# A change to a kernel

A Trainium2 kernel in raw Bass. Each change is traced through the code before it is run; then its result is given, and at the end why.

## The inputs

The reference program's inputs, by name, type and shape:

~~~text
x: float32 [2, 1024, 256]
ctx_1024: float32 [2, 154, 256]
L0_xattn_Wq: float32 [256, 256]
L0_xattn_b_q: float32 [256]
L0_xattn_Wk: float32 [256, 256]
L0_xattn_b_k: float32 [256]
L0_xattn_Wv: float32 [256, 256]
L0_xattn_b_v: float32 [256]
L0_xattn_Wo: float32 [256, 256]
L0_xattn_b_o: float32 [256]
L0_ffn_fast_b: float32 [16, 16]
L0_ffn_w_fc: float32 [1024, 256]
L0_ffn_w_proj: float32 [256, 1024]
L0_ffn_u: float32 [1024, 16]
L0_ffn_v: float32 [16, 256]
L0_ffn_gate: float32 []
L1_xattn_wq_w: float32 [256, 256]
L1_xattn_wk_w: float32 [256, 256]
L1_xattn_wv_w: float32 [256, 256]
L1_xattn_dense_w: float32 [256, 256]
L1_xattn_wq_b: float32 [256]
L1_xattn_wk_b: float32 [256]
L1_xattn_wv_b: float32 [256]
L1_xattn_dense_b: float32 [256]
L1_ffn_w_queries: float32 [256, 256]
L1_ffn_keys: float32 [4, 128, 2, 32]
L1_ffn_down_embed: float32 [4096, 256]
L1_ffn_up_embed: float32 [4096, 256]
L1_ffn_w_gate: float32 [512, 256]
L1_ffn_w_up: float32 [512, 256]
L1_ffn_w_down: float32 [256, 512]
L2_xattn_Wq: float32 [256, 256]
L2_xattn_Wk: float32 [256, 256]
L2_xattn_Wv: float32 [256, 256]
L2_xattn_Wo: float32 [256, 256]
L2_ffn_gate_weight: float32 [8, 256]
L2_ffn_w_gate: float32 [8, 128, 256]
L2_ffn_w_up: float32 [8, 128, 256]
L2_ffn_w_down: float32 [8, 256, 128]
L2_ffn_ws_gate: float32 [256, 256]
L2_ffn_ws_up: float32 [256, 256]
L2_ffn_ws_down: float32 [256, 256]
L3_xattn_Wq: float32 [256, 256]
L3_xattn_bq: float32 [256]
L3_xattn_Wk: float32 [256, 256]
L3_xattn_bk: float32 [256]
L3_xattn_Wv: float32 [256, 256]
L3_xattn_bv: float32 [256]
L3_xattn_Wo: float32 [256, 256]
L3_xattn_bo: float32 [256]
L3_ffn_Wg: float32 [256, 8]
L3_ffn_We: float32 [8, 256, 256]
L3_ffn_be: float32 [8, 256]
~~~

## The kernel

This version passes the check below. Parts that the changes do not touch are left out, as marked.

~~~python
from contextlib import ExitStack
import concourse.bass as bass
import numpy as np
from concourse import mybir
FP, BF, U32 = mybir.dt.float32, mybir.dt.bfloat16, mybir.dt.uint32
ALU, ACT, AX = mybir.AluOpType, mybir.ActivationFunctionType, mybir.AxisListType
P = 128
STOP = None
B, T, D = 2, 1024, 256
S = 154
H, DH = 16, 16
KT = D // P
NCH, CH = 4, 512
TI = CH // P
SR = S - P
SP_ = 160
G4 = 4
EPS = 1e-5
HID0, RANK = 1024, 16
NKEY, TOPK, PH, NEXP1, INTER = 128, 8, 4, 4096, 512
E2, M2 = 8, 10
E3 = 8
U = SP_ // 16
EXT = T + SP_
TOPC = 6
RING, GRP = 20, 4
NG = PH * TOPK // GRP
Q_PARTS, K_PARTS = (0, 0, 0, 1, 1, 1, 2), (0, 1, 2, 0, 1, 2, 0)
NB = len(Q_PARTS)
MROW = NB * DH
SWAP = [lane ^ 1 for lane in range(32)]
MAX_UNITS = [(i, h, min(h + 6, H)) for i in range(TI) for h in range(0, H, 6)]
NU = len(MAX_UNITS)
STEPS = dict(kv=(2, 0, 2), attn1=(1, 3, 2, 0, 2, 1, 1), attn2=(1, 3, 2, 0, 2, 1, 1), ffn1=(1, 0, 0, 1, 0, 2, 2), ffn2=(2, (0, 1, 1, 0, 1, 2, 0, 1, 1, 0), 0, 3, 2))
TERN_ROWS = {1: range(0, 4), 2: range(4, 8), 3: range(8, 10)}
ATTN_PACK = dict(wq=KT * D, wk=KT * D, wv=KT * D, wo=KT * D, bq=2, bk=2, bv=D, bo=D)
CORR_PACK = ATTN_PACK
# ... lines 38 to 41 left out
CONST_PACK = dict(ident=P, mask8=8, padrow=1, iota8=8, selh=2 * 32, valid=SP_)
LATE_PACK = dict(iota=T, ctxr=KT * B * SP_)
ROPE_PACK = dict(cos=T, sin=T)
def columns(pack):
    at, out = 0, {}
    for name, n in pack.items():
        out[name] = slice(at, at + n)
        at += n
    return out, at
# ... lines 51 to 65 left out
def build(nc, io, stop=None):
# ... lines 67 to 69 left out
    def instance(n):
        return sum(p[0] == phases[n][0] for p in phases[:n])
    def next_front(n):
        f = sum(m <= n for m in fronts)
        if f >= len(fronts):
            return None
        m = fronts[f]
        kind, b, _ = phases[n]
        if phases[m][0] == "ffn3" and phases[m - 1][0] == "out3":
            return f if kind == "out3" and b == 1 else None
        return f if n == (fronts[f - 1] if f else 0) else None
    def is_tail(n):
        f = next_front(n)
        return f is not None and phases[fronts[f]][2] == phases[n][2]
    def stack_of(n):
        return n + 1 if n + 1 < len(phases) and phases[n + 1][0] == "attn" else None
    def stacks_before(f):
        return sum(phases[m][0] == "attn" for m in fronts[:f])
    ctx = ExitStack()
    with ctx:
        def sb(name, shape, dt=FP):
            return ctx.enter_context(nc.sbuf_tensor(name, shape, dt))
        def sem(name):
            return ctx.enter_context(nc.semaphore(name))
# ... lines 94 to 96 left out
        xt = sb("xt", [P, KT, CH])
# ... lines 98 to 100 left out
        AC, AN = columns(ATTN_PACK)
        CC, CN = columns(CORR_PACK)
# ... lines 103 to 105 left out
        F3, F3N = columns(FFN3_PACK)
        KC, KN = columns(CONST_PACK)
# ... lines 108 to 111 left out
        wf = sb("wf", [P, max(4096, F1N, F2N, F3N)])
# ... lines 113 to 120 left out
        psum = ctx.enter_context(nc.psum_tensor("psum", [P, 8, 512], FP))
        scrq = nc.dram_tensor("scr_queries", (3, D, CH), BF).ap()
        scrk = nc.dram_tensor("scr_keys", (3, D, B * SP_), BF).ap()
        scr1 = nc.dram_tensor("scr_corr", (4, P, T + 16), FP).ap()
        scr2 = nc.dram_tensor("scr_roll", (B, H, 2 * T), FP).ap()
        scrv = nc.dram_tensor("scr_v", (B, SP_, D), FP).ap()
        def bank(i):
            return psum[:, i, :]
# ... lines 129 to 134 left out
        def w(name, kt=KT, where=wattn, cols=AC):
            return where[:, cols[name]].rearrange("p (k n) -> p k n", k=kt)
        def keys(b):
            at = b * H * SP_ // 2
            return bufB[:, at:at + H * SP_ // 2].bitcast(BF).rearrange("p (h k) -> p h k", h=H)
        VA_AT = H * SP_
        QS_AT = VA_AT + 4 * 512
        QP_AT = QS_AT + H * CH // 2
        queries = bufB[:, QS_AT:QP_AT].bitcast(BF).rearrange("p (h n) -> p h n", h=H)
        qparts = bufB[:, QP_AT:QP_AT + 3 * CH].bitcast(BF).rearrange("p (z g n) -> p z g n", z=3, g=2)
        def vmain(b):
            return bufB[:, VA_AT + b * 512:VA_AT + (b + 1) * 512]
        def vrest(b):
            at = VA_AT + 1024 + b * 512
            return bufB[:, at:at + 512].rearrange("p (g n) -> p g n", g=G4)
# ... lines 150 to 154 left out
        fr_var, fr_std, fr_xn, fr_tp, fr_ev = (sem(s) for s in ("fr_var", "fr_std", "fr_xn", "fr_tp", "fr_ev"))
# ... lines 156 to 172 left out
        f3_lg, f3_ls, f3_ex, f3_gt, f3_gp, f3_gs, f3_b, f3_y, f3_x = (
            sem(s) for s in ("f3_lg", "f3_ls", "f3_ex", "f3_gt", "f3_gp", "f3_gs", "f3_b", "f3_y", "f3_x"))
# ... lines 175 to 183 left out
        def normed(f):
            kind, _, c = phases[fronts[f]]
            return xg[c % 3] if kind == "ffn1" else xa
        def enter(eng, me, n):
            if n:
                for e, s in ends.items():
                    if e != me:
                        eng.wait_ge(s, n)
        def leave(eng, me):
            eng.drain().then_inc(ends[me], 1)
        def after_phase(kind, layer):
            name = f"attn{layer or 1}" if kind == "attn" else kind
            return STEPS[name][-1] if name in STEPS else 0
        class Gather:
            def __init__(self):
                self.named = self.taken = 0
            def take(self, count):
                first = self.taken
                self.taken = min(self.named, first + count)
                return range(first, self.taken)
            def rest(self, c):
                return self.take(max(0, (c + 1) * TI * NG - self.taken))
        class Own:
            def __init__(self, eng, s):
                self.eng, self.s, self.n = eng, s, 0
            def mark(self, ins):
                self.n += 1
                ins.then_inc(self.s, 1)
            def wait(self):
                self.eng.wait_ge(self.s, self.n)
            def link(self, ins):
                self.mark(ins)
                self.wait()
        def A(at, n):
            return bufA[:, at:at + n]
# ... lines 219 to 242 left out
        def f0(name):
            return raw0[:, F0[name]]
        def w1(name, kt=KT):
            return w(name, kt, wf, F1)
# ... lines 247 to 264 left out
        def w2(name, kt=KT):
            return w(name, kt, wf, F2)
# ... lines 267 to 274 left out
        def w3(name, kt=KT):
            return w(name, kt, wf, F3)
# ... lines 277 to 285 left out
        gatet = A(512, 512)
# ... lines 287 to 297 left out
        def kst(b, g):
            return bufB[:, (2 * b + g) * U * P:(2 * b + g + 1) * U * P].rearrange("p (u n) -> p u n", u=U)
        def vst(b, g):
            at = 4 * U * P + (2 * b + g) * U * P
            return bufB[:, at:at + U * P].rearrange("p (u n) -> p u n", u=U)
        def roll(a):
            at = 2400 + a * (T + SP_) if a < 2 else (a - 2) * (T + SP_)
            return A(at, T + SP_)
        @block.tensor
        def _(eng):
            mm = eng.matmul
            def front(f):
                if f is None:
                    return
                eng.wait_ge(fr_xn, TI * (f + 1))
                if f:
                    eng.wait_ge(fr_ev, KT * f)
                if stacks_before(f):
                    eng.wait_ge(sk_p, stacks_before(f))
                for kt in range(KT):
                    for i in range(TI):
                        ins = eng.transpose(psum[:, 6 + kt, i * P:(i + 1) * P], normed(f)[:, i, kt * P:(kt + 1) * P], ident)
                    ins.then_inc(fr_tp, 1)
            def stack(n):
                if n is None:
                    return
                f = front_of[n]
                eng.wait_ge(fr_ev, KT * (f + 1))
                for g in range(2):
                    for kt in range(KT):
                        ins = mm(bank(6 + g), w("wq")[:, kt, g * P:(g + 1) * P], xt[:, kt, :], start=kt == 0, stop=kt == KT - 1)
                ins.then_inc(sk_q, 1)
            def kv(n, layer):
# ... lines 331 to 340 left out
                for b in range(B):
                    o = psum[:, 4 + b, 0:D]
                    for kt in range(KT):
                        mm(o, ctxt[:, kt, b * S:b * S + P], w("wv")[:, kt, :], start=kt == 0, stop=False)
                    mm(o, valid[:, 0:P], bias, start=False, stop=True)
                    for j in range(4):
                        o = psum[32 * j:32 * j + SR, 4 + b, D:2 * D]
                        for kt in range(KT):
                            mm(o, ctxt[:, kt, b * S + P:(b + 1) * S], w("wv")[:, kt, :], start=kt == 0, stop=False)
                        ins = mm(o, valid[:, 0:SR], bias, start=False, stop=True)
                ins.then_inc(kv_v, 1)
                if n == 0:
                    front(0)
                stack(stack_of(n))
            def attn(n, layer, c):
# ... lines 356 to 359 left out
                for u, (i, h0, h1) in enumerate(MAX_UNITS):
# ... lines 361 to 363 left out
                    for h in range(h0, h1):
                        z, at = (h - h0) // 3, (h - h0) % 3 * S
                        ins = mm(psum[:, pair + z, at:at + S], queries[0:MROW, h, i * P:(i + 1) * P], keys(b)[0:MROW, h, 0:S],
                                 start=True, stop=True)
                    ins.then_inc(at_p1, 1)
                eng.wait_ge(at_mx, NU * (k + 1))
# ... lines 370 to 374 left out
                def weigh(G):
                    eng.wait_ge(at_ex, 12 * k + 3 * G + 3)
                    if G:
                        eng.wait_ge(at_ou, 4 * k + G)
                    p = probs[G % 2]
                    mm(bank(5), vrest(b)[:, G, :], p[:, 4, :], start=True, stop=False, skip_group_check=True)
                    for j in range(4):
                        h = 4 * G + j
                        ins = mm(psum[32 * j:32 * j + 32, 5, :], vmain(b)[:, h * 32:h * 32 + 32], p[:, j, :],
                                 start=False, stop=True, skip_group_check=True)
                    ins.then_inc(at_pv, 1)
                for G in range(G4):
                    for a in range(2):
                        if G:
                            eng.wait_ge(at_ex, 12 * k + 3 * (G - 1) + a + 1)
                        for z in range(2):
                            ins = mm(bank(2 * a + z), keys(b)[0:MROW + 1, 4 * G + 2 * a + z, 0:P],
                                     queries[0:MROW + 1, 4 * G + 2 * a + z, :], start=True, stop=True)
                        ins.then_inc(at_s2, 1)
                    if G:
                        eng.wait_ge(at_ex, 12 * k + 3 * G)
                    for j in range(4):
                        ins = mm(psum[32 * j:32 * j + 32, 4, :], keys(b)[0:MROW + 1, 4 * G + j, P:SP_],
                                 queries[0:MROW + 1, 4 * G + j, :], start=True, stop=True, skip_group_check=True)
                    ins.then_inc(at_s2, 1)
                    if G:
                        weigh(G - 1)
                    if G == 0 and not is_tail(n):
                        front(next_front(n))
                    if G == 1:
                        stack(stack_of(n))
# ... lines 406 to 417 left out
                for i in range(TI):
# ... lines 419 to 421 left out
                    if layer == 1:
                        ins = mm(psum[:, i, 0:D], valid[:, 0:P], wattn[0:1, AC["bo"]], start=False, stop=True)
                    ins.then_inc(at_wo, 1)
                if is_tail(n):
                    front(next_front(n))
            def tern(n):
                enter(eng, "pe", n)
                eng.wait_ge(ld_f0, 16)
                eng.wait_ge(tn_w, 1)
                mm(psum[0:RANK, 0, 0:D], f0("fbt")[0:RANK, :], f0("v")[0:RANK, :], start=True, stop=True).then_inc(tn_z, 1)
                eng.wait_ge(tn_zs, 1)
                for m in range(8):
                    if m >= 2:
                        eng.wait_ge(tn_nat, m - 1)
                    mm(psum[:, 1 + m % 2, 0:D], utg[0:RANK, m * P:(m + 1) * P], lowv[0:RANK, :],
                       start=True, stop=True).then_inc(tn_u, 1)
                eng.wait_ge(tn_nat, 8)
                for t in range(8):
# ... lines 440 to 451 left out
            def ffn0(n, c):
# ... lines 453 to 455 left out
                for m in range(8):
# ... lines 457 to 460 left out
                    ins.then_inc(f0_h, 1)
                front(next_front(n))
                stack(stack_of(n))
                eng.wait_ge(f0_sq, 8 * k + 8)
# ... lines 465 to 470 left out
            def ffn1(n, c):
# ... lines 472 to 480 left out
                def similarities(i):
                    if i >= 2:
                        eng.wait_ge(f1_tk, 4 * k + i - 1)
                    for p in range(2):
                        ins = mm(bank(2 * (i % 2) + p), q1[:, p, i * P:(i + 1) * P], w1("keys")[:, p, :], start=True, stop=True)
                    ins.then_inc(f1_sim, 1)
                similarities(0)
                similarities(1)
                for m in range(4):
# ... lines 490 to 495 left out
                    if m < 2:
                        similarities(m + 2)
                front(next_front(n))
                stack(stack_of(n))
                eng.wait_ge(f1_tk, 4 * k + 4)
# ... lines 501 to 505 left out
            def ffn2(n, c):
# ... lines 507 to 513 left out
                                 start=kt == 0, stop=kt == KT - 1)
                ins.then_inc(f2_lg, 1)
                gu = w2("gu").rearrange("p k (m r n) -> p k m r n", m=M2, r=2)
                for m in range(M2):
                    if m >= 2:
                        eng.wait_ge(f2_hm, M2 * k + m - 1)
                    for r in range(2):
                        for kt in range(KT):
                            ins = mm(bank(2 * (m % 2) + r), gu[:, kt, m, r, :], x[:, kt, :], start=kt == 0, stop=kt == KT - 1)
                    ins.then_inc(f2_g, 1)
                front(next_front(n))
                stack(stack_of(n))
                eng.wait_ge(f2_hm, M2 * (k + 1))
                down = w2("down", M2)
                for y in range(TI * 9):
                    i, e = y // 9, y % 9
                    if y >= 5:
                        eng.wait_ge(f2_x, TI * 9 * k + y - 4)
                    ms = (8, 9) if e == 8 else (e,)
                    for m in ms:
                        ins = mm(psum[:, y % 5, 0:D], hm2[:, m, i * P:(i + 1) * P], down[:, m, :], start=m == ms[0], stop=m == ms[-1])
                    ins.then_inc(f2_y, 1)
            def ffn3(n, c):
                k, x = instance(n), xt
                enter(eng, "pe", n)
                eng.wait_ge(ld_f3, 16)
                eng.wait_ge(fr_ev, KT * (front_of[n] + 1))
                for i in range(TI):
                    for kt in range(KT):
                        ins = mm(psum[:, 5, i * E3:(i + 1) * E3], x[:, kt, i * P:(i + 1) * P], w3("gate")[:, kt, :],
                                 start=kt == 0, stop=kt == KT - 1)
                ins.then_inc(f3_lg, 1)
                for y in range(TI * 4):
                    i, e = y // 4, y % 4
                    if y >= 4:
                        eng.wait_ge(f3_x, TI * 4 * k + y - 3)
                    for kt in range(KT):
                        ins = mm(bank(y % 4), x[:, kt, i * P:(i + 1) * P], w3("we")[:, kt, e * 512:(e + 1) * 512],
                                 start=kt == 0, stop=kt == KT - 1)
                    ins.then_inc(f3_y, 1)
                    if y == 3:
                        eng.wait_ge(f3_gt, k + 1)
                        for t in range(TI):
                            ins = eng.transpose(psum[0:E3, 4, t * P:(t + 1) * P], gate3[:, t * E3:(t + 1) * E3], ident)
                        ins.then_inc(f3_gp, 1)
                front(next_front(n))
                eng.wait_ge(f3_gs, k + 1)
                for i in range(TI):
                    ins = mm(psum[:, 4 + i // 2, (i % 2) * D:(i % 2 + 1) * D], gatet[0:E3, i * P:(i + 1) * P],
                             wf[0:E3, F3["be"]], start=True, stop=True)
                ins.then_inc(f3_b, 1)
            def kv3(n):
                enter(eng, "pe", n)
                eng.wait_ge(ld_attn, 16 * 4)
                eng.wait_ge(ld_late, 16)
                for g in range(2):
                    for kt in range(KT):
                        ins = mm(psum[:, g, 0:B * S], w("wk", KT, wattn, CC)[:, kt, g * P:(g + 1) * P], ctxt[:, kt, :],
                                 start=kt == 0, stop=kt == KT - 1)
                ins.then_inc(k3_k, 1)
                for b in range(B):
                    for r, (a, z) in enumerate(((0, P), (P, SP_))):
                        o = psum[0:z - a, 2 + b, r * D:(r + 1) * D]
                        for kt in range(KT):
                            mm(o, ctxr[:, kt, b * SP_ + a:b * SP_ + z], w("wv", KT, wattn, CC)[:, kt, :], start=kt == 0, stop=False)
                        ins = mm(o, valid[:, a:z], wattn[0:1, CC["bv"]], start=False, stop=True)
                ins.then_inc(k3_v, 1)
            def q3(n, c):
                k, x = instance(n), xt
                enter(eng, "pe", n)
                eng.wait_ge(fr_ev, KT * (front_of[n] + 1))
                for g in range(2):
                    for kt in range(KT):
                        ins = mm(bank(g), w("wq", KT, wattn, CC)[:, kt, g * P:(g + 1) * P], x[:, kt, :], start=kt == 0, stop=kt == KT - 1)
                ins.then_inc(q3_q, 1)
                front(next_front(n))
            def top(b):
                eng.wait_ge(co_rd, 32 * (b + 1))
                for g in range(2):
                    for N in range(2):
                        ins = mm(psum[0:32, 6 + N, :], selh[:, g, :], c2[2 * b + g][:, N * 512:(N + 1) * 512], start=g == 0, stop=g == 1,
                                 skip_group_check=True)
                ins.then_inc(co_m, 1)
            def corr(n, b):
                enter(eng, "pe", n)
                if b:
                    top(b - 1)
                for g in range(2):
                    for N in range(2):
                        for u in range(U):
                            ins = mm(bank(2 * g + N), kst(b, g)[:, u, :], qx[:, g, 16 * u + N * 512:16 * u + N * 512 + 512],
                                     start=u == 0, stop=u == U - 1)
                    ins.then_inc(co_c, 1)
            def out3(n, b):
                enter(eng, "pe", n)
                eng.wait_ge(tp_rd, 32 * (b + 1))
                for g in range(2):
# ... lines 611 to 616 left out
                    if g == 0 and b < B - 1:
                        top(b + 1)
                front(next_front(n))
                eng.wait_ge(o3_s, 4 * b + 4)
                for i in range(8):
# ... lines 622 to 633 left out
        def _(eng):
            act = eng.activation
            own = Own(eng, own_act)
            def front(f):
                if f is None:
                    return
                for kt in range(KT):
                    eng.wait_ge(fr_tp, KT * f + kt + 1)
                    act(xt[:, kt, :], bank(6 + kt), ACT.Copy).then_inc(fr_ev, 1)
            def stack(n):
                if n is None or phases[n][1] == 2:
                    return
                eng.wait_ge(sk_q, instance(n) + 1)
                eng.wait_ge(kv_wr, 16 * (phases[n][1] + 1))
                for g in range(2):
                    act(qf[:, g, :], bank(6 + g), ACT.Identity, bias=bqs[:, g:g + 1], scale=0.25).then_inc(sk_f, 1)
                    act(qparts[:, 0, g, :], bank(6 + g), ACT.Identity, bias=bqs[:, g:g + 1], scale=0.25).then_inc(sk_f, 1)
            gather = Gather()
            def gather_steps(groups):
                for g in groups:
                    eng.wait_ge(f1_dot, g + 1)
                    if g >= 4:
                        eng.wait_ge(f1_acc, g - 3)
                    act(thalf[:, g % 4, :], dots[:, g % 4, :], ACT.Tanh, scale=0.5).then_inc(f1_th, 1)
            def deviation(f):
                if f is None:
                    return
                kind, layer, c = phases[fronts[f]]
                if (kind, layer) == ("attn", 2):
                    gather_steps(gather.rest(c))
                if kind == "ffn1" and c >= 3:
                    gather_steps(gather.rest(c - 3))
                eng.wait_ge(fr_var, f + 1)
                act(stdev[:, :], vare[:, :], ACT.Sqrt).then_inc(fr_std, 1)
            def kv(n, layer):
# ... lines 669 to 678 left out
                if n == 0:
                    front(0)
                stack(stack_of(n))
                gather_steps(gather.take(STEPS["kv"][1]))
            def attn(n, layer, c):
# ... lines 684 to 691 left out
                def unload(G):
                    eng.wait_ge(at_pv, 4 * k + G + 1)
                    act(oun[:, G, :], bank(5), ACT.Copy).then_inc(at_ou, 1)
                for G in range(G4):
# ... lines 696 to 705 left out
                    if G == 0:
                        if not is_tail(n):
                            front(next_front(n))
                        gather_steps(before[0:1])
                    if G == 1:
# ... lines 711 to 722 left out
                if is_tail(n):
                    deviation(next_front(n))
                    front(next_front(n))
                gather_steps(gather.take(STEPS[f"attn{layer or 1}"][5]))
            def tern(n):
# ... lines 728 to 739 left out
            def ffn0(n, c):
                k = instance(n)
                enter(eng, "act", n)
                deviation(next_front(n))
                for m in range(8):
                    eng.wait_ge(f0_h, 8 * k + m + 1)
                    act(hid0[:, m, :], bank(m % 4), ACT.Relu).then_inc(f0_r, 1)
                front(next_front(n))
                stack(stack_of(n))
            def ffn1(n, c):
# ... lines 750 to 761 left out
                gather_steps(gather.take(STEPS["ffn1"][2]))
                front(next_front(n))
                eng.wait_ge(f1_sc, k + 1)
                act(ex1[:, :], ex1[:, :], ACT.Exp).then_inc(f1_se, 1)
# ... lines 766 to 770 left out
            def ffn2(n, c):
# ... lines 772 to 784 left out
                deviation(next_front(n))
                front(next_front(n))
                gather_steps(gather.take(STEPS["ffn2"][3]))
                stack(stack_of(n))
                for _ in range(TI):
                    gather_steps(gather.take(STEPS["ffn2"][2]))
            def ffn3(n, c):
                k = instance(n)
                enter(eng, "act", n)
                deviation(next_front(n))
                eng.wait_ge(f3_ls, k + 1)
                act(ex3[:, :], ex3[:, :], ACT.Exp).then_inc(f3_ex, 1)
                eng.wait_ge(f3_gp, k + 1)
                act(gatet[0:E3, :], psum[0:E3, 4, :], ACT.Copy).then_inc(f3_gs, 1)
                front(next_front(n))
            def kv3(n):
                enter(eng, "act", n)
                eng.wait_ge(k3_k, 1)
                for g in range(2):
                    for b in range(B):
                        act(k3t[:, g, b * SP_:b * SP_ + S], psum[:, g, b * S:(b + 1) * S], ACT.Identity,
                            bias=wattn[:, CC["bk"].start + g:CC["bk"].start + g + 1]).then_inc(k3_kt, 1)
                eng.wait_ge(k3_v, 1)
                for b in range(B):
                    act(v3m[:, b, :], psum[:, 2 + b, 0:D], ACT.Copy).then_inc(k3_vs, 1)
                    act(v3r[0:32, b, :], psum[0:32, 2 + b, D:2 * D], ACT.Copy).then_inc(k3_vs, 1)
            def q3(n, c):
                k = instance(n)
                enter(eng, "act", n)
                deviation(next_front(n))
                eng.wait_ge(q3_q, k + 1)
                at = (c % 2) * CH
                for g in range(2):
                    bias = wattn[:, CC["bq"].start + g:CC["bq"].start + g + 1]
                    act(qx[:, g, at:at + CH], bank(g), ACT.Identity, bias=bias)
                    if c % 2 == 0:
                        act(qx[:, g, T:EXT], psum[:, g, 0:SP_], ACT.Identity, bias=bias)
                front(next_front(n))
            def top(b):
                eng.wait_ge(tp_n, b + 1)
                act(topw[0:H, 0:8], topw[0:H, 0:8], ACT.Exp).then_inc(tp_e, 1)
            def corr(n, b):
                enter(eng, "act", n)
                if b:
                    eng.wait_ge(co_wr, 32 * b)
                    top(b - 1)
                for g in range(2):
                    eng.wait_ge(co_c, 2 * b + g + 1)
                    act(c1[g][:, 0:T], psum[:, 2 * g:2 * g + 2, :].rearrange("p a n -> p (a n)"), ACT.Copy).then_inc(co_s, 1)
                    act(c1[g][:, T:T + 16], psum[:, 2 * g, 0:16], ACT.Copy).then_inc(co_s, 1)
            def out3(n, b):
                enter(eng, "act", n)
                deviation(next_front(n))
                for g in range(2):
                    for N in range(2):
                        eng.wait_ge(o3_o, 4 * b + 2 * g + N + 1)
                        act(ot3[:, g, N * 512:(N + 1) * 512], bank(2 * g + N), ACT.Copy).then_inc(o3_s, 1)
                    if g == 0 and b < B - 1:
                        top(b + 1)
                front(next_front(n))
# ... lines 845 to 851 left out
        def _(eng):
            own = Own(eng, own_dve)
            tt, ts, stt = eng.tensor_tensor, eng.tensor_scalar, eng.scalar_tensor_tensor
            def cast(ap, shape):
                return ap.broadcast_to(shape)
            gather, added = Gather(), []
            def dot(g, j):
                c, i = g // (TI * NG), g // NG % TI
                row = ring[:, GRP * (g % (RING // GRP)) + j, 0:D]
                return eng.tensor_tensor_reduce(row, xg[c % 3][:, i, :], row, 1.0, 0.0, ALU.mult, ALU.add, dots[:, g % 4, j:j + 1])
            def add_row(g, j):
                x = x_sb[:, g // NG, :]
                return stt(x, ring[:, GRP * (g % (RING // GRP)) + j, D:2 * D], ew[:, g % 4, j:j + 1], x, ALU.mult, ALU.add)
            def step(g, more):
# ... lines 866 to 868 left out
                if more:
                    dot(g + 1, 0)
                own.wait()
                own.mark(stt(ew[:, s, :], thalf[:, s, :], 1.0, ew[:, s, :], ALU.add, ALU.mult))
                if more:
                    dot(g + 1, 1)
                if g:
                    eng.wait_ge(f1_acc, g)
                own.wait()
                own.mark(add_row(g, 0))
                if more:
                    dot(g + 1, 2)
                own.wait()
                own.mark(add_row(g, 1))
                if more:
                    dot(g + 1, 3).then_inc(f1_dot, 1)
                own.wait()
                own.link(add_row(g, 2))
                add_row(g, 3).then_inc(f1_acc, 1)
                added.append(g)
            def gather_steps(groups):
                for g in groups:
                    eng.wait_ge(gathered[g % (RING // GRP)], 16 * GRP * (g // (RING // GRP) + 1))
                    if g > len(added):
                        step(g - 1, True)
                    else:
                        for j in range(GRP):
                            ins = dot(g, j)
                        ins.then_inc(f1_dot, 1)
            def gather_all(c):
                if c < 0:
                    return
                gather_steps(gather.rest(c))
                if len(added) < (c + 1) * TI * NG:
                    step(len(added), False)
                eng.wait_ge(f1_acc, (c + 1) * TI * NG)
            def front(f):
                if f is None:
                    return
                kind, layer, c = phases[fronts[f]]
                if (kind, layer) == ("attn", 2):
                    gather_all(c)
                if kind == "ffn1":
                    gather_all(c - 3)
                if f == 1:
                    eng.wait_ge(ld_x, 16)
                for i in range(TI):
                    own.mark(eng.bn_stats(stats[:, i, :], x_sb[:, c * TI + i, :]))
                own.wait()
                for i in range(TI):
                    own.mark(eng.bn_aggr(mv[:, i, :], stats[:, i, :]))
                own.wait()
                ts(vare[:, :], mv[:, :, 1], EPS, None, ALU.add).then_inc(fr_var, 1)
                eng.wait_ge(fr_std, f + 1)
                own.link(eng.reciprocal(rstd[:, :], stdev[:, :]))
                own.link(tt(newton[:, :], rstd[:, :], rstd[:, :], ALU.mult))
                own.link(stt(newton[:, :], newton[:, :], -0.5, vare[:, :], ALU.mult, ALU.mult))
                own.link(stt(rstd[:, :], newton[:, :], 1.5, rstd[:, :], ALU.add, ALU.mult))
                if f:
                    eng.wait_ge(fr_tp, KT * f)
                for i in range(TI):
                    ts(normed(f)[:, i, :], x_sb[:, c * TI + i, :], mv[:, i, 0:1], rstd[:, i:i + 1], ALU.subtract, ALU.mult)\
                        .then_inc(fr_xn, 1)
            def add_x(c, i, src):
                return tt(x_sb[:, c * TI + i, :], x_sb[:, c * TI + i, :], src, ALU.add)
            def split(src, parts):
                own.link(tt(src, src, parts[0], ALU.subtract))
                own.link(eng.tensor_copy(parts[1], src))
                return tt(parts[2], src, parts[1], ALU.subtract)
# ... lines 938 to 955 left out
            def kv(n, layer):
# ... lines 957 to 963 left out
                own.mark(eng.memset(kts[:, :, :, S:SP_], 0.0))
                own.wait()
                eng.sem_inc(kv_m, 1)
                gather_steps(gather.take(STEPS["kv"][0]))
                eng.wait_ge(kv_kt, 2 * (layer + 1))
                if layer == 2:
# ... lines 970 to 972 left out
                    for g in range(2):
                        own.mark(tt(kts[:, g, :, 0:S], kts[:, g, :, 0:S], cos, ALU.mult))
                        own.mark(tt(ksw[:, g, :, 0:S], ksw[:, g, :, 0:S], sin, ALU.mult))
                    own.wait()
                    own.link(tt(kts, kts, ksw, ALU.add))
                own.link(eng.tensor_copy(kparts[:, 0], kts))
# ... lines 979 to 990 left out
            def attn(n, layer, c):
                k = instance(n)
                enter(eng, "dve", n)
                for u, (i, h0, h1) in enumerate(MAX_UNITS):
# ... lines 995 to 999 left out
                    else:
                        own.mark(eng.reduce_max(m4[:, i, h0:h0 + 3], psum[:, pair, 0:3 * S].rearrange("p (b s) -> p b s", b=3), AX.X))
                        own.mark(eng.reduce_max(m4[:, i, h0 + 3:h1], psum[:, pair + 1, 0:(nh - 3) * S].rearrange("p (b s) -> p b s", b=nh - 3), AX.X))
                        own.wait()
                        eng.sem_inc(at_mx, 1)
                    if u == 5:
                        gather_steps(gather.take(STEPS[f"attn{layer or 1}"][0]))
                if not is_tail(n):
                    front(next_front(n))
                gather_steps(gather.take(STEPS[f"attn{layer or 1}"][1]))
                stack(stack_of(n))
# ... lines 1011 to 1026 left out
                for i in range(TI):
                    eng.wait_ge(at_wo, 4 * k + i + 1)
                    own.mark(add_x(c, i, psum[:, i, 0:D]))
                if is_tail(n):
                    own.wait()
                    front(next_front(n))
                gather_steps(gather.take(STEPS[f"attn{layer or 1}"][5]))
            def scales():
                eng.wait_ge(ld_f0, 16)
                own.mark(eng.tensor_reduce(absum[:, 0:8], fcnat, AX.X, ALU.add, apply_absolute_value=True))
                own.link(eng.tensor_reduce(absum[:, 8:10], projnat, AX.X, ALU.add, apply_absolute_value=True))
                own.mark(ts(sclip[:, 0:8], absum[:, 0:8], 1.0 / D, 1e-5, ALU.mult, ALU.max))
                own.link(ts(sclip[:, 8:10], absum[:, 8:10], 1.0 / HID0, 1e-5, ALU.mult, ALU.max))
                own.mark(ts(hi_th, sclip, 0.5, None, ALU.mult))
                own.link(ts(lo_th, sclip, -0.5, None, ALU.mult))
            def ternary(rows):
                for r in rows:
                    nat, n_ = (fcnat[:, r, :], D) if r < 8 else (projnat[:, r - 8, :], HID0)
                    own.mark(ts(tplus[:, 0:n_], nat, hi_th[:, r:r + 1], sclip[:, r:r + 1], ALU.is_gt, ALU.mult))
                    own.link(ts(tminus[:, 0:n_], nat, lo_th[:, r:r + 1], sclip[:, r:r + 1], ALU.is_lt, ALU.mult))
                    own.link(tt(nat, tplus[:, 0:n_], tminus[:, 0:n_], ALU.subtract))
            def tern(n):
                enter(eng, "dve", n)
                ts(utg[0:RANK, :], utg[0:RANK, :], f0("gate")[0:RANK, :], None, ALU.mult).then_inc(tn_w, 1)
                for r in range(8):
                    eng.wait_ge(tn_u, r + 1)
                    tt(fcnat[:, r, :], fcnat[:, r, :], psum[:, 1 + r % 2, 0:D], ALU.add).then_inc(tn_nat, 1)
            def ffn0(n, c):
                k = instance(n)
                enter(eng, "dve", n)
                front(next_front(n))
                for m in range(8):
                    eng.wait_ge(f0_r, 8 * k + m + 1)
                    tt(hid0[:, m, :], hid0[:, m, :], hid0[:, m, :], ALU.mult).then_inc(f0_sq, 1)
                stack(stack_of(n))
                for i in range(TI):
                    eng.wait_ge(f0_y, 4 * k + i + 1)
                    add_x(c, i, psum[:, 4 + i % 2, 0:D]).then_inc(f0_x, 1)
            def ffn1(n, c):
                k = instance(n)
                enter(eng, "dve", n)
                front(next_front(n))
                gather_steps(gather.take(STEPS["ffn1"][0]))
                for i in range(TI):
                    eng.wait_ge(f1_sim, 4 * k + i + 1)
                    for p in range(2):
                        for h in range(PH):
                            own.mark(eng.max(topv[:, p, i * PH + h, :], psum[:, 2 * (i % 2) + p, h * NKEY:(h + 1) * NKEY]))
                    own.wait()
                    for p in range(2):
                        for h in range(PH):
# ... lines 1078 to 1086 left out
                R = 16
                own.link(tt(sums, cast(topv[:, 0].unsqueeze(3), [P, R, 8, 8]), cast(topv[:, 1].unsqueeze(2), [P, R, 8, 8]), ALU.add))
                for r in range(R):
                    own.mark(eng.max(best[:, r, :], sums[:, r].rearrange("p i j -> p (i j)")))
                own.wait()
                ex = ex1.rearrange("p (r k) -> p r k", r=R)
                tt(ex, best, cast(best[:, :, 0:1], [P, R, 8]), ALU.subtract).then_inc(f1_sc, 1)
                for r in range(R):
                    own.mark(eng.max_index(pos[:, r * 8:r * 8 + 8], best[:, r, :], sums[:, r].rearrange("p i j -> p (i j)")))
                own.wait()
                stack(stack_of(n))
                gather_steps(gather.take(STEPS["ffn1"][3]))
                own.mark(ts(pside[0], pos, 3, None, ALU.logical_shift_right))
                own.link(ts(pside[1], pos, 7, None, ALU.bitwise_and))
                for z in range(2):
                    own.mark(eng.tensor_copy(psidef[z], pside[z]))
                own.wait()
                for z in range(2):
                    own.mark(tt(eq[z].rearrange("p r k j -> p (r k) j"), cast(psidef[z].unsqueeze(2), [P, P, 8]),
                                cast(iota8.unsqueeze(1), [P, P, 8]), ALU.is_equal))
                own.wait()
                for z in range(2):
                    own.mark(tt(eq[z], eq[z], cast(topf[:, z].unsqueeze(2), [P, R, 8, 8]), ALU.mult))
                own.wait()
                for z in range(2):
                    own.mark(eng.reduce_sum(pick[z], eq[z].rearrange("p r k j -> p (r k) j"), AX.X))
                own.wait()
                own.link(stt(rowf, pick[0], float(NKEY), pick[1], ALU.mult, ALU.add))
                gather_steps(gather.take(STEPS["ffn1"][4]))
# ... lines 1116 to 1120 left out
                for i in range(TI):
                    eng.wait_ge(f1_y, 4 * k + i + 1)
                    own.mark(add_x(c, i, psum[:, i, 0:D]))
                own.wait()
                gather.named += TI * NG
                gather_steps(gather.take(STEPS["ffn1"][5]))
            def ffn2(n, c):
# ... lines 1128 to 1137 left out
                for m in range(M2):
                    eng.wait_ge(f2_sg, M2 * k + m + 1)
                    tt(hm2[:, m, :], sg2[:, m % 2, :], bank(2 * (m % 2) + 1), ALU.mult).then_inc(f2_hm, 1)
                    gather_steps(gather.take(STEPS["ffn2"][1][m]))
                front(next_front(n))
                gather_steps(gather.take(STEPS["ffn2"][3]))
                stack(stack_of(n))
                for y in range(TI * 9):
# ... lines 1146 to 1149 left out
                    src = psum[:, y % 5, 0:D]
                    ins = add_x(c, i, src) if e == 8 else stt(
                        x_sb[:, c * TI + i, :], src, comb2[0][:, i, e:e + 1], x_sb[:, c * TI + i, :], ALU.mult, ALU.add)
                    ins.then_inc(f2_x, 1)
                    if e == 8:
                        gather_steps(gather.take(STEPS["ffn2"][2]))
            def best_two(src, tv, ti, tf):
                for i in range(TI):
                    own.mark(eng.max(tv[:, i, :], src[:, i * 8:(i + 1) * 8]))
                own.wait()
                for i in range(TI):
                    own.mark(eng.max_index(ti[:, i, :], tv[:, i, :], src[:, i * 8:(i + 1) * 8]))
                own.wait()
                own.link(eng.tensor_copy(tf, ti))
            def spread(comb, tv, tf, scale):
                shape = [P, TI, 8]
                for r in range(2):
                    own.mark(tt(comb[r], cast(tf[:, :, r:r + 1], shape), cast(iota8.unsqueeze(1), shape), ALU.is_equal))
                own.wait()
                for r in range(2):
                    own.mark(tt(comb[r], comb[r], cast(tv[:, :, r:r + 1], shape), ALU.mult))
                own.wait()
                own.link(tt(comb[2], comb[0], comb[1], ALU.add))
                own.link(tt(comb[0], comb[2], cast(scale.unsqueeze(2), shape), ALU.mult))
            def ffn3(n, c):
                k = instance(n)
                enter(eng, "dve", n)
                front(next_front(n))
                eng.wait_ge(f3_lg, k + 1)
                lg = psum[:, 5, 0:TI * E3].rearrange("p (i e) -> p i e", i=TI)
                shape = [P, TI, E3]
                ex = ex3.rearrange("p (i e) -> p i e", i=TI)
                own.link(eng.reduce_max(mx3, lg, AX.X))
                tt(ex, lg, cast(mx3.unsqueeze(2), shape), ALU.subtract).then_inc(f3_ls, 1)
                eng.wait_ge(f3_ex, k + 1)
                own.link(eng.reduce_sum(s3[0], ex, AX.X))
                own.link(eng.reciprocal(s3[1], s3[0]))
                own.link(tt(pr3.rearrange("p (i e) -> p i e", i=TI), ex, cast(s3[1].unsqueeze(2), shape), ALU.mult))
                best_two(pr3, tv3, ti3, tf3)
                own.link(tt(s3[2], tv3[:, :, 0], tv3[:, :, 1], ALU.add))
                own.link(eng.reciprocal(s3[3], s3[2]))
                spread(comb3, tv3, tf3, s3[3])
                eng.sem_inc(f3_gt, 1)
                for y in range(TI * 4):
                    i, K = y // 4, TI * 4 * k + y
                    eng.wait_ge(f3_y, K + 1)
                    if y % 4:
                        eng.wait_ge(f3_x, K)
                    for r in range(2):
                        e = 2 * (y % 4) + r
                        ins = stt(x_sb[:, c * TI + i, :], psum[:, y % 4, r * D:(r + 1) * D], comb3[0][:, i, e:e + 1],
                                  x_sb[:, c * TI + i, :], ALU.mult, ALU.add)
                        if r == 0:
                            own.link(ins)
                    ins.then_inc(f3_x, 1)
                eng.wait_ge(f3_x, TI * 4 * (k + 1))
                eng.wait_ge(f3_b, k + 1)
                for i in range(TI):
                    add_x(c, i, psum[:, 4 + i // 2, (i % 2) * D:(i % 2 + 1) * D])
            def kv3(n):
                enter(eng, "dve", n)
                for g in range(2):
                    for b in range(B):
                        own.mark(eng.memset(k3t[:, g, b * SP_ + S:(b + 1) * SP_], 0.0))
                own.wait()
                eng.wait_ge(k3_kt, 4)
                shape = [P, U, 8, 16]
                mask = cast(mask8.unsqueeze(1).unsqueeze(3), shape)
                for b in range(B):
                    for g in range(2):
                        src = k3t[:, g, b * SP_:(b + 1) * SP_].rearrange("p (u s) -> p u s", u=U)
                        tt(kst(b, g).rearrange("p u (h s) -> p u h s", h=8), cast(src.unsqueeze(2), shape), mask, ALU.mult)
            def top(b):
                r = slice(0, H)
                eng.wait_ge(co_m, b + 1)
                if b:
                    eng.wait_ge(tp_wr, 32 * b)
                own.link(eng.tensor_copy(cor[r, :], psum[r, 6:8, :].rearrange("p a n -> p (a n)")))
                own.link(eng.max(topm[r, :], cor[r, :]))
                own.mark(eng.max_index(topj[r, :], topm[r, :], cor[r, :]))
                tt(topw[r, :], topm[r, :], cast(topm[r, 0:1], [H, 8]), ALU.subtract).then_inc(tp_n, 1)
                own.wait()
                own.link(eng.tensor_copy(topjf[r, :], topj[r, :]))
                own.link(ts(topjf[r, :], topjf[r, :], -1.0, float(T), ALU.mult, ALU.add))
                own.link(ts(topm[r, :], topjf[r, :], float(T), float(T), ALU.is_ge, ALU.mult))
                own.link(tt(topjf[r, :], topjf[r, :], topm[r, :], ALU.subtract))
                eng.wait_ge(tp_e, b + 1)
                own.link(eng.reduce_sum(rsum3[r, 0:1], topw[r, 0:TOPC], AX.X))
                own.link(eng.reciprocal(rsum3[r, 1:2], rsum3[r, 0:1]))
                own.link(ts(topw[r, :], topw[r, :], rsum3[r, 1:2], None, ALU.mult))
                for k in range(TOPC):
                    out = rollw if k == 0 else rollt[k % 2]
                    own.link(ts(out[r, :], iota[r, :], topjf[r, k:k + 1], topw[r, k:k + 1], ALU.is_equal, ALU.mult))
                    if k:
                        own.link(tt(rollw[r, :], rollw[r, :], out[r, :], ALU.add))
                eng.sem_inc(tp_r, 1)
            def out3(n, b):
                enter(eng, "dve", n)
                front(next_front(n))
                if b < B - 1:
                    top(b + 1)
                eng.wait_ge(o3_bo, b + 1)
                for i in range(8):
                    eng.wait_ge(o3_y, 8 * b + i + 1)
                    add_x(2 * b, i, psum[:, 4 + i % 2, 0:D]).then_inc(o3_x, 1)
            def q3(n):
                enter(eng, "dve", n)
                front(next_front(n))
            def corr(n, b):
                enter(eng, "dve", n)
                if b:
                    top(b - 1)
                else:
                    shape = [P, U, 8, 16]
                    mask = cast(mask8.unsqueeze(1).unsqueeze(3), shape)
                    eng.wait_ge(k3_rd, 16 * 32)
                    for b in range(B):
                        for g in range(2):
                            tt(vst(b, g).rearrange("p u (h d) -> p u h d", h=8), cast(v3s[:, 2 * b + g].unsqueeze(2), shape), mask, ALU.mult)
# ... lines 1269 to 1275 left out
        def _(eng):
            own = Own(eng, own_pool)
            for b in range(B):
                own.mark(eng.memset(vmain(b).rearrange("p (h n) -> p h n", h=H)[:, :, DH:32], 1.0))
                own.mark(eng.memset(vrest(b), 0.0))
            own.wait()
            for b in range(B):
                for j in range(4):
                    ins = eng.memset(vrest(b)[32 * j:32 * j + SR, :, j * 32 + DH:j * 32 + 32], 1.0)
            ins.then_inc(kv_z, 1)
            def add_bias(kind, layer, signal):
                for n, (kind_, layer_, c) in enumerate(phases):
                    if kind_ == kind and layer_ in layer:
                        enter(eng, "pool", n)
                        tiles = range(c * TI, (c + 1) * TI) if kind == "attn" else range(8 * layer_, 8 * layer_ + 8)
                        for t in tiles:
                            ins = eng.tensor_tensor(x_sb[:, t, :], x_sb[:, t, :], wattn[:, AC["bo"]], ALU.add)
                        ins.then_inc(signal, 1)
            add_bias("attn", (0,), at_bo)
            def fetch(g):
                c, s, at = g // (TI * NG), g % (RING // GRP), g % (TI * NG) * GRP
                if at == 0:
                    eng.wait_ge(f1_idx, 2 * (c + 1))
                if g >= RING // GRP:
                    eng.wait_ge(f1_acc, g - RING // GRP + 1)
                for j in range(GRP):
                    eng.indirect_dma_start(ring[:, s * GRP + j, :], None, io["table"],
                                           bass.IndirectOffsetOnAxis(ap=rowid[c % 3][:, at + j:at + j + 1], axis=0))\
                        .then_inc(gathered[s], 16)
# ... lines 1305 to 1309 left out
        def _(eng):
            loads = {}
            def load(dst, src, s):
                loads[s.name] = (s, loads.get(s.name, (s, 0))[1] + 16)
                eng.dma_start(dst, src).then_inc(s, 16)
            def last(kind, layer):
                ns = [n for n, p in enumerate(phases) if p[0] == kind and p[1] == layer]
                return max(ns) if ns else None
            def after(n):
                for s in ends.values():
                    eng.wait_ge(s, n + 1)
# ... lines 1321 to 1333 left out
            def top(b):
                eng.wait_ge(tp_r, b + 1)
                for z in range(2):
                    eng.dma_start(scr2[b, :, z * T:(z + 1) * T], rollw[0:H, :]).then_inc(tp_wr, 16)
                eng.wait_ge(tp_wr, 32 * (b + 1))
                for g in range(2):
                    src = bass.AP(scr2.tensor, (H * b + 8 * g) * 2 * T + T - SP_ - 15, [[2 * T, 8], [1, 16], [1, T + SP_]])
                    eng.dma_start(roll(2 * b + g), src).then_inc(tp_rd, 16)
# ... lines 1342 to 1347 left out
            for n, (kind, layer, c) in enumerate(phases):
# ... lines 1349 to 1406 left out
                if n == last("ffn0", 0):
                    after(n)
                    load(wf[:, 0:F1N], io["ffn1"], ld_f1)
                if n == last("ffn1", 1):
                    after(n)
                    load(wf[:, 0:F2N], io["ffn2"], ld_f2)
                if n == last("ffn2", 2):
                    after(n)
                    load(wf[:, 0:F3N], io["ffn3"], ld_f3)
            eng.wait_ge(end_pool, 1)
            eng.wait_ge(stored, 16 * NCH)
            for s, count in loads.values():
                eng.wait_ge(s, count)
def packed(widths, **arrays):
    cols, n = columns(widths)
    out = np.zeros((P, n), np.float32)
    for name, a in arrays.items():
        a = np.asarray(a, np.float32).reshape(a.shape[0], -1)
        out[:a.shape[0], cols[name]] = a
    return out
def by_rows(w):
    w = np.asarray(w)
    return w.reshape(-1, P, w.shape[1]).transpose(1, 0, 2)
def per_feature(b):
    return np.asarray(b).reshape(2, P).T
def on_all(row):
    return np.broadcast_to(np.asarray(row).reshape(1, -1), (P, np.size(row)))
# ... lines 1434 to 1451 left out
def kernel(**inputs):
# ... lines 1453 to 1456 left out
    def attention(wq, wk, wv, wo, bq, bk, bv, bo):
        return packed(ATTN_PACK, wq=by_rows(wq), wk=by_rows(wk), wv=by_rows(wv), wo=by_rows(wo), bq=per_feature(bq),
                      bk=per_feature(bk), bv=on_all(bv), bo=on_all(bo))
# ... lines 1460 to 1489 left out
    ins, io = {}, {}
    for name, v in arrays.items():
        ins[f"in_{name}"] = np.ascontiguousarray(v)
        io[name] = nc.dram_tensor(f"in_{name}", v.shape, FP, kind="ExternalInput").ap()
    io["out"] = nc.dram_tensor("out", (B * T, D), FP, kind="ExternalOutput").ap()
# ... lines 1495 to 1498 left out
~~~

## The check

Each version is built for the chip and then run in the instruction-level simulator with its race detector on. The run must end, and the outputs must be finite and agree with the reference within bounds. A version can fail by a data race, a semaphore race, a deadlock, NaN or inf, wrong values, a read of memory that it has not written, or a refusal by the build. The simulator fills memory that was never written with NaN and refuses most reads of bytes that still belong to an earlier tile.

## Change 1, to the kernel above

~~~diff
--- before.py
+++ after.py
@@ -556,12 +556,13 @@
                         for t in range(TI):
                             ins = eng.transpose(psum[0:E3, 4, t * P:(t + 1) * P], gate3[:, t * E3:(t + 1) * E3], ident)
                         ins.then_inc(f3_gp, 1)
-                front(next_front(n))
-                eng.wait_ge(f3_gs, k + 1)
-                for i in range(TI):
-                    ins = mm(psum[:, 4 + i // 2, (i % 2) * D:(i % 2 + 1) * D], gatet[0:E3, i * P:(i + 1) * P],
-                             wf[0:E3, F3["be"]], start=True, stop=True)
-                ins.then_inc(f3_b, 1)
+                    if y == 4 * TI - 5:
+                        eng.wait_ge(f3_gs, k + 1)
+                        for t in range(TI):
+                            ins = mm(psum[:, 4 + t // 2, (t % 2) * D:(t % 2 + 1) * D], gatet[0:E3, t * P:(t + 1) * P],
+                                     wf[0:E3, F3["be"]], start=True, stop=True)
+                        ins.then_inc(f3_b, 1)
+                front(next_front(n))
             def kv3(n):
                 enter(eng, "pe", n)
                 eng.wait_ge(ld_attn, 16 * 4)
@@ -1192,6 +1193,12 @@
                 eng.sem_inc(f3_gt, 1)
                 for y in range(TI * 4):
                     i, K = y // 4, TI * 4 * k + y
+                    if y == 4 * TI - 4:
+                        eng.wait_ge(f3_b, k + 1)
+                        eng.wait_ge(f3_x, K)
+                        for t in range(TI):
+                            own.mark(add_x(c, t, psum[:, 4 + t // 2, (t % 2) * D:(t % 2 + 1) * D]))
+                        own.wait()
                     eng.wait_ge(f3_y, K + 1)
                     if y % 4:
                         eng.wait_ge(f3_x, K)
@@ -1202,10 +1209,6 @@
                         if r == 0:
                             own.link(ins)
                     ins.then_inc(f3_x, 1)
-                eng.wait_ge(f3_x, TI * 4 * (k + 1))
-                eng.wait_ge(f3_b, k + 1)
-                for i in range(TI):
-                    add_x(c, i, psum[:, 4 + i // 2, (i % 2) * D:(i % 2 + 1) * D])
             def kv3(n):
                 enter(eng, "dve", n)
                 for g in range(2):
~~~

### Trace

1. Hunks in order.
 - PE, `ffn3`: the bias matmuls into banks 4 and 5 move from after the `y` loop to inside it, at `y == 4 * TI - 5`. They keep their `f3_gs` wait and their `f3_b` increment. `front(next_front(n))` now follows the loop directly, so it comes after the bias instead of before it.
 - DVE, `ffn3`, first part: at `y == 4 * TI - 4` there are waits on `f3_b` and `f3_x`, four marked `add_x` from banks 4 and 5 into `x_sb`, and `own.wait()`.
 - DVE, `ffn3`, second part: the closing waits on `f3_x` and `f3_b` and the four `add_x` after the loop are gone.

2. Trip numbers. `TI` is 4, so `y` runs 0 to 15. The PE insert fires once, at `y == 11`; the DVE insert fires once, at `y == 12`. The PE test is a sibling of `if y == 3:` inside the loop, after `ins.then_inc(f3_y, 1)`. The rebinding of `ins` therefore cannot move the `f3_y` increment. The inner name is `t`, so `i` and `e` survive on both engines.

3. Can PE at `y == 11` overwrite something in bank 4 that is still needed? Bank 4 holds the transposes issued at `y == 3` into `psum[0:E3, 4, ...]`. Their only printed reader is ACT: `act(gatet[0:E3, :], psum[0:E3, 4, :], ACT.Copy).then_inc(f3_gs, 1)`. The increment sits on the reading instruction, so it fires on its completion. PE issues `eng.wait_ge(f3_gs, k + 1)` before the first bias matmul. That same wait also covers `gatet`, which the matmul reads: ACT has written all 512 columns on partitions 0 to 7. The bank and the operand are both closed by that one line.

4. Can PE overwrite bank 5 while DVE reads the logits? The logits lie in columns 0 to 31. DVE reads them in `reduce_max(mx3, lg, AX.X)`, which is linked, and in `tt(ex, lg, ...)`, which increments `f3_ls`. ACT waits on `f3_ls` before the Exp, and DVE waits on `f3_ex` before going on to `spread` and `eng.sem_inc(f3_gt, 1)`. PE waited on `f3_gt` at `y == 3`, well before `y == 11`. The chain DVE read, `f3_ls`, ACT, `f3_ex`, DVE, `f3_gt`, PE is complete, so no logit read remains in flight.

5. Do the accumulate bits suffer? The Trainium skill's PSUM page says a first matmul clears the bits of the whole bank over its quadrants, so an open group there would lose its partial sum. The logit groups in bank 5 all stopped before `f3_lg`, and bank 4 held transposes only. Each bias matmul is a whole group, `start=True, stop=True`. For t = 0 and 1 the outputs are bank 4 columns 0:256 and 256:512; t = 2 and 3 do the same in bank 5. The second clears bits but not data, and nothing accumulates afterwards. The `we` groups are in banks 0 to 3, and `y == 11` has stopped before the insert. Nothing is lost.

6. Does the insert make a cycle? PE reaches `y == 11` after `f3_x` ≥ 16k + 8, that is after DVE trip 7, whose only PE need is `f3_y` ≥ 16k + 8, already issued. At the insert PE needs `f3_gs`. ACT's order is `deviation`, `f3_ls`, Exp, `f3_gp`, copy, then `front`. `deviation` needs `fr_var` from the DVE `front` at the start of the phase. That DVE front needs `fr_std` from this deviation and `fr_tp` of an earlier front. `f3_gp` was issued at `y == 3`. ACT's own `front` waits for PE transposes, but stands after the `f3_gs` increment. ACT cannot be blocked behind work that PE has yet to issue.

7. The other side: DVE at `y == 12` waits on `f3_b` ≥ k + 1 and `f3_x` ≥ 16k + 12. Trips 0 to 11 give exactly 12 increments, all issued before it. `f3_b` comes from PE at `y == 11`, whose needs are met by DVE trip 7. PE at `y == 12` needs `f3_x` ≥ 16k + 9, from DVE trip 8. At `y == 15` PE needs 16k + 12, from trip 11. DVE trips 8 to 11 are ahead of the new waits, so neither engine waits on the other in a ring.

8. Is `x_sb` ordered? The four adds update tiles 0 to 3 of chunk c. Tiles 0 to 2 were last written by trips 0 to 11. The r = 0 instruction is linked, and the r = 1 instruction carries `f3_x`. The Vector page of the Trainium skill warns that program order alone does not make a read after a write safe; here `eng.wait_ge(f3_x, K)` with K = 16k + 12 covers every one of them. Tile 3 is next written at `y == 12`, r = 0. That trip skips the `if y % 4` wait, which raises the question whether its read of tile 3 is ordered after the new add. `own.wait()` after the four marks answers it, since `own.n` then includes all four.

9. Which waits vanished? The final `f3_x` ≥ 16(k + 1) ordered trip 15 before the old adds on tile 3; those adds no longer come after it, so that purpose is gone. Trip 15's last instruction remains without a local wait. The end of the phase is covered by `eng.drain().then_inc(ends[me], 1)`, and other engines enter through `ends`. Previously the unmarked final adds rested on that same drain. The next DVE `ffn3` works on another chunk, and the early banks 0 to 3 of the next instance are reused after PE's `enter`. The loop that calls `leave` and the stores lie partly in left-out lines.

10. PSUM banks in time: DVE reads banks 4 and 5 after `f3_b`, while PE can be writing banks 0 to 3 and later, in `front`, banks 6 and 7. ACT reads 6 and 7. No shared bank appears. PE next touches bank 5 in the following phase, after `enter`.

11. Does moving `front` matter? It still follows all `xt` reads in the loop, so ACT's rewrite of `xt` after `fr_tp` comes behind them. The bias reads `gatet` and `wf`, not `xt`. The `be` row came with `ld_f3`, awaited on entry.

12. Operands: `add_x` has one PSUM input and one SBUF input, fp32, legal on DVE. `own.mark` adds one increment to each instruction, and those adds carry no other. The `f3_b` and `f3_x` totals are unchanged, at 1 and 16 per instance. The sum for tile 3 takes the bias first, which changes only rounding.

13. No fault is left. The riskiest new access is the add into tiles 0 to 3 in the middle of the expert sums, closed by `eng.wait_ge(f3_x, K)` before it and `own.wait()` after it. The overwriting of banks 4 and 5 is closed by `f3_gs` and `f3_gt`. The forecast is a pass.

Verdict before the run: it passes the check (chance of passing: 94 in 100).

### Result

The version passed the check.

## Why change 1 passed

A near version failed with a data race:

~~~text
RaceCondition: Single-core race (core 0)
WRITE(xt) without proper synchronization with prior op READ(xt) which is PE instruction #3256, but this WRITE is only synchronized with PE instructions through #3247.
Prior Instruction I-4249 :  PE Matmult wait:S[f3_x]>=7 out=[dt.float32@psum_set+1024:[[4096, 128], [1, 512]]] in=[dt.float32@wf_set+1040:[[7696, 128], [1, 512]], dt.float32@xt_set+256:[[1024, 128], [1, 128]]] start_tensor_calc=True stop_tensor_calc=False tile_size=(128, 128) tile_position=(0, 0) 
[cut]
~~~

From that version to this one:

~~~diff
--- before.py
+++ after.py
@@ -557,6 +557,4 @@
                             ins = eng.transpose(psum[0:E3, 4, t * P:(t + 1) * P], gate3[:, t * E3:(t + 1) * E3], ident)
                         ins.then_inc(f3_gp, 1)
-                    if y == 7:
-                        front(next_front(n))
                     if y == 4 * TI - 5:
                         eng.wait_ge(f3_gs, k + 1)
@@ -565,4 +563,5 @@
                                      wf[0:E3, F3["be"]], start=True, stop=True)
                         ins.then_inc(f3_b, 1)
+                front(next_front(n))
             def kv3(n):
                 enter(eng, "pe", n)
~~~

The place most easily broken is `xt`. PE `ffn3` reads it in every `we` matmul up to `y == 15`, and ACT's `front` overwrites it once `fr_tp` arrives. In the passing version `front(next_front(n))` stands after the loop, so its transposes, which carry `fr_tp`, come after every `xt` read. The rule, that matmuls complete in program order, is the TensorE skill page's.

The near version called `front` at `y == 7`. The message's read waits for `f3_x` >= 7, which with `16k + y - 3` and k = 0 gives y = 10. Its PSUM offset of 1024 is bank 2, and `xt_set+256` is tile 2, kt 0. That matmul follows the early `front`. The write is ordered only through PE #3247, and the read is #3256. Counting eight transposes and two matmuls per trip, and assuming ids count only these, #3247 is the fourth transpose, the one that signals kt 0. The message names the buffer and the read but cuts off the write; the only printed write of `xt` is ACT's `act(xt[:, kt, :], ...)` in `front`, and its kt 0 trip waits for just that signal.

The original kernel also had `front` after the loop. The moved bias matmuls read `gatet` and `wf`, not `xt`; `f3_gs` and `f3_gt` guard banks 4 and 5, and `f3_x` with `own.wait()` guards `x_sb`.

On a chip. No chip run of this version is shown, and a pass in the simulator leaves that open.

The trace in hindsight. The forecast was right. Step 11 decided it: `front` still follows all `xt` reads, which is exactly what the near version broke. Step 13 ranked the `x_sb` add as riskiest; that add is closed by `eng.wait_ge(f3_x, K)` and `own.wait()`, as step 8 says. The counts 16k + 8, 16k + 9 and 16k + 12 recount correctly. Step 9 left the `leave` loop and the stores to left-out lines; the pass shows no simulator race there.

To carry over. When a call that signals another engine to overwrite a buffer is moved relative to a loop, check that every read of that buffer's old contents in the loop is issued before the signal on the same in-order PE stream.
